# A change to a kernel

A Trainium2 kernel in raw Bass. Each change is traced through the code before it is run; then its result is given, and at the end why.

## The inputs

From the reference program:

~~~python
kernel_name = 'mk_perceiver_d1_seqx_r4_1cd5a0'
~~~

The reference program's inputs, by name, type and shape:

~~~text
x: float32 [4, 64, 256]
ctx_512: float32 [4, 1024, 128]
L0_xattn_Wq: float32 [256, 1024]
L0_xattn_Wk: float32 [128, 1024]
L0_xattn_Wv: float32 [128, 1024]
L0_xattn_Wo: float32 [1024, 256]
L0_xattn_bo: float32 [256]
L0_attn_k: float32 [2048, 256]
L0_attn_v: float32 [2048, 256]
L0_ffn_router_w: float32 [8, 256]
L0_ffn_w1: float32 [8, 256, 1024]
L0_ffn_b1: float32 [8, 1024]
L0_ffn_w2: float32 [8, 1024, 256]
L0_ffn_b2: float32 [8, 256]
~~~

## The kernel

This version passes the check below. Parts that the changes do not touch are left out, as marked.

~~~python
from contextlib import ExitStack
import concourse.bass as bass
# ... lines 3 to 14 stand in the diff
    INNER = wq.shape[1]
    HD = 64
    H = INNER // HD
    NBANK = bank_k.shape[0]
    E, _, HID = w1.shape
    CAP = int(SEQ * 2.0 / E) + 1
    TOK = B * SEQ
    NJ = TOK // P
    DC = D // P
    KC = KEYS // P
    MC = INNER // P
    NB = NBANK // P
    HC = HID // P
    TPB = H * SEQ // P
    TILES = B * TPB
    GT = 4
    GROUPS = TILES // GT
    SLOTS = 2 * CAP
    AS = NJ * SLOTS
    RING = 4
    with ExitStack() as stack:
        def sb(name, shape, dt=F32):
            return stack.enter_context(nc.sbuf_tensor(name, shape, dt))
        def sem(name):
            return stack.enter_context(nc.semaphore(name))
# ... lines 40 to 60 stand in the diff
        v_sb = sb("v_sb", [P, NB, D])
        ident = sb("ident", [P, P])
        rw_sb = sb("rw_sb", [E, D])
        rwT = sb("rwT", [P, DC, E])
        b1_sb = sb("b1_sb", [E * HC, P])
        b1T = sb("b1T", [P, E * HC])
        earlier = sb("earlier", [P, P])
        later = sb("later", [P, P])
        slot_no = sb("slot_no", [P, NJ, AS])
# ... lines 70 to 75 left out
        nmax = sb("nmax", [P, TILES])
        den = sb("den", [P, TILES])
        rden = sb("rden", [P, TILES])
# ... lines 79 to 82 left out
        lexp = sb("lexp", [P, NJ, E])
        lsum = sb("lsum", [P, NJ])
        lrec = sb("lrec", [P, NJ])
        prob = sb("prob", [P, NJ, E])
        rank_ge = sb("rank_ge", [P, NJ, E])
        rank_gt = sb("rank_gt", [P, NJ, E])
# ... lines 89 to 105 stand in the diff
        at = 0
        def carve(n):
            nonlocal at
# ... lines 109 to 115 stand in the diff
        h_in = region_t[:, 1024:1024 + 2 * HC * AS].rearrange("p (n m s) -> p n m s", n=2, m=HC)
        h_act = region_t[:, 4096:4096 + 2 * HC * AS].rearrange("p (n m s) -> p n m s", n=2, m=HC)
        fin = region_t[:, 6144:6144 + NJ * D].rearrange("p (j d) -> p j d", j=NJ)
        ps = stack.enter_context(nc.psum_tensor("ps", [P, 2, 4 * BANK], F32))
        def bank(r, n, width=BANK):
            return ps[:, r, n * BANK:n * BANK + width]
        def score_ps(g):
            return ps[:, 0, (g % 2) * KEYS:(g % 2 + 1) * KEYS]
        TURN0, TURN1, PV, MISC = range(4)
        x_in, wk_in, wq_in, wv_in, wo_in, bo_in = (sem(f"{n}_in") for n in ("x", "wk", "wq", "wv", "wo", "bo"))
        ctx_ld = [sem(f"ctx{b}_in") for b in range(B)]
        rw_in, b1_in, b2_in, k_in, v_in = (sem(f"{n}_in") for n in ("rw", "b1", "b2", "k", "v"))
        w1_in = [sem(f"w1_slot{n}_in") for n in range(RING)]
        w2_in = [sem(f"w2_slot{n}_in") for n in range(RING)]
# ... lines 130 to 134 left out
        rstd_ok = sem("rstd_ok")
        normed = sem("normed")
# ... lines 137 to 142 stand in the diff
        scored = sem("scored")
        maxed = sem("maxed")
# ... lines 145 to 147 left out
        misc_act = sem("misc_act")
# ... lines 149 to 152 left out
        x1T_ps = sem("x1T_ps")
        x1T_ok = sem("x1T_ok")
        vp_ps = sem("vp_ps")
# ... lines 156 to 173 left out
        gather_act = sem("gather_act")
        hid_ps = sem("hid_ps")
        hid_in = sem("hid_in")
# ... lines 177 to 181 left out
        y_ok = sem("y_ok")
        mixed = sem("mixed")
# ... lines 184 to 190 stand in the diff
        pair_at, pairs = {}, 0
        for g in range(STEPS):
            if g >= 2:
                pair_at["p", g - 2] = pairs
                pairs += 1
# ... lines 196 to 201 stand in the diff
            return even(kind, n) + 1
        MISC_ORDER = [("r", 0), ("r", 1), ("r", 2), ("r", 3), ("r", 4), ("v", 0), ("v", 1), ("r", 5), ("r", 6), ("r", 7)]
        misc_no = {key: n for n, key in enumerate(MISC_ORDER)}
        block = stack.enter_context(nc.Block())
        @block.sync
        def _(sp):
            def expert(e):
                n = e % RING
                if e < RING:
                    if n == 1:
                        sp.wait_ge(turned, odd("k", 3) + 1)
                    if n == 2:
                        sp.wait_ge(pv_ps, GROUPS)
                    if n == 3:
# ... lines 216 to 238 stand in the diff
            sp.dma_start(b2_bc, b2.rearrange("(a e) d -> a e d", a=1).to_broadcast([AS, E, D])).then_inc(b2_in, 16)
            expert(2)
            for e in range(RING, E):
                expert(e)
            out_v = out.rearrange("(j b) s d -> j (b s) d", j=NJ)
            for j in range(NJ):
                sp.wait_ge(fin_ok, j + 1)
                sp.dma_start(out_v[j], fin[:, j]).then_inc(out_done, 16)
            sp.wait_ge(out_done, 16 * NJ)
        @block.gpsimd
        def _(pool):
# ... lines 250 to 255 left out
            def power():
                pool.tensor_tensor(rstd[:, lo:hi], vare[:, lo:hi], mhalf[:, 0:1].to_broadcast([P, hi - lo]),
                                   ALU.pow).then_inc(rstd_ok, 1)
            link(pool.memset(mhalf[:, :], -0.5))
            link(pool.memset(ident[:, :], 0.0))
            pool.affine_select(out=ident[:, :], in_=ident[:, :], compare_op=ALU.not_equal, fill=1.0,
                               base=0, pattern=[[-1, P]], channel_multiplier=1).then_inc(consts, 1)
# ... lines 263 to 268 stand in the diff
                pool.tensor_tensor(x1[:, j], x_sb[:, j], bo_bc[:, :], ALU.add).then_inc(resid, 1)
            for m, sign, rows, cols in ((earlier, 1, slice(64, P), slice(0, 64)), (later, -1, slice(0, 64), slice(64, P))):
# ... lines 271 to 276 left out
            for j in range(NJ):
                for n in range(2):
# ... lines 279 to 284 stand in the diff
                n += 1
                if kind == "ln":
                    pool.wait_ge(var_ok, n)
                    power()
                else:
                    pool.wait_ge(var_ok, n)
                    pool.tensor_tensor(rnorm[:, lo:hi], msq[:, lo:hi], mhalf[:, 0:1], ALU.pow).then_inc(rstd_ok, 1)
        @block.tensor
# ... lines 293 to 299 stand in the diff
                    mm = pe.transpose(dst, src, idn)
                mm.then_inc(turned, 1)
            def turn_pair(u, sources):
                for half in range(2):
                    turn(u + half, [(bank(1, half)[:, n * P:(n + 1) * P], src, ident[:, :])
# ... lines 305 to 360 stand in the diff
                turn_pair(even("p", g), [[probs[:, g % 3, c * P:(c + 1) * P] for c in range(4 * half, 4 * half + 4)]
                                         for half in range(2)])
            def spread_recip(k):
                pe.wait_ge(recip, k + 1)
                n = misc_no["r", k]
                if n:
                    pe.wait_ge(misc_act, n)
                if k == 5:
                    pe.wait_ge(x1_ok, 1)
                if k == 6:
                    pe.wait_ge(x1T_ok, 1)
                for q in range(GT):
                    g = GT * k + q
                    mm = pe.transpose(bank(1, MISC)[:, q * P:(q + 1) * P], rden[:, g:g + 1].to_broadcast([P, P]), ident[:, :])
                mm.then_inc(misc_ps, 1)
# ... lines 376 to 387 stand in the diff
                if j == 0 and half == 0:
                    pe.wait_ge(wv_in, 16)
                if half == 0:
                    pe.wait_ge(attended, 4 * j + 4)
                if j == 0:
                    dst = bank(1, MISC)
                    pe.wait_ge(misc_act, misc_no["v", half])
# ... lines 395 to 407 stand in the diff
                if j == 0:
                    pe.wait_ge(misc_act, misc_no["v", 1] + 1)
                else:
                    pe.wait_ge(vp_out, 2)
                    pe.wait_ge(misc_act, len(MISC_ORDER))
                for m in range(MC):
                    mm = pe.matmul(bank(1, MISC)[:, 0:D], aT[:, m, :], wo_sb[:, m, :], start=(m == 0), stop=(m == MC - 1))
                mm.then_inc(wo_ps, 1)
            def turn_x1(j):
                pe.wait_ge(normed, NJ + j + 1)
                dst = bank(1, MISC)
                if j:
                    pe.wait_ge(x1_ok, 2)
                for c in range(DC):
                    mm = pe.transpose(dst[:, c * P:(c + 1) * P], xn[:, j, c * P:(c + 1) * P], ident[:, :])
                mm.then_inc(x1T_ps, 1)
# ... lines 424 to 439 stand in the diff
                for u in range(4):
                    for n in range(4):
                        i = 4 * u + n
                        mm = pe.transpose(bank(j, u)[:, n * P:(n + 1) * P], act_bank[:, j, i * P:(i + 1) * P], ident[:, :])
                    mm.then_inc(actT_ps, 1)
            def bank_values(j):
# ... lines 446 to 448 left out
                for i in range(NB):
                    mm = pe.matmul(bank(j, 0)[:, 0:D], actT[:, j, i, :], v_sb[:, i, :], start=(i == 0), stop=(i == NB - 1))
                mm.then_inc(bank_out, 1)
            def turn_x2(j):
                pe.wait_ge(normed, 2 * NJ + j + 1)
                for c in range(DC):
                    mm = pe.transpose(bank(j, 1)[:, c * P:(c + 1) * P], xn[:, j, c * P:(c + 1) * P], ident[:, :])
                mm.then_inc(x2T_ps, 1)
            def router(j):
                pe.wait_ge(x2T_ok, j + 1)
                for c in range(DC):
                    mm = pe.matmul(bank(j, 1)[:, D:D + E], xT[:, c, j * P:(j + 1) * P], rwT[:, c, :],
                                   start=(c == 0), stop=(c == DC - 1))
                mm.then_inc(logit_ps, 1)
            def spread_prob(j):
                pe.wait_ge(prob_ok, j + 1)
                for e in range(E):
                    mm = pe.transpose(bank(j, 2 + e // 4)[:, (e % 4) * P:(e % 4 + 1) * P],
                                      prob[:, j, e:e + 1].to_broadcast([P, P]), ident[:, :])
                mm.then_inc(spread_ps, 1)
            def gather(j):
                pe.wait_ge(own_ok, j + 1)
                for c in range(DC):
                    mm = pe.matmul(bank(j, c)[:, 0:E * SLOTS], xn[:, j, c * P:(c + 1) * P], own[:, j],
# ... lines 473 to 489 stand in the diff
                pe.wait_ge(gated_ok, e + 1)
                if e:
                    pe.wait_ge(gatedT_ok, e)
                for j in range(NJ):
                    mm = pe.transpose(bank(1, 0)[0:AS, j * P:(j + 1) * P], gated[:, e % 2, j, :], ident[:, :])
                mm.then_inc(gatedT_ps, 1)
            def expert_down(e):
                n = e % RING
                pe.wait_ge(w2_in[n], 16 * (e // RING + 1))
# ... lines 499 to 501 left out
                for m in range(HC):
                    mm = pe.matmul(bank(1, 1)[0:AS, 0:D], h_act[:, e % 2, m, :], w2_sb[n][:, m, :],
                                   start=(m == 0), stop=(m == HC - 1))
                mm.then_inc(y_ps, 1)
            def mix(e):
                pe.wait_ge(y_ok, e + 1)
                pe.wait_ge(gatedT_ok, e + 1)
                for j in range(NJ):
                    mm = pe.matmul(bank(1, 2 + j)[:, 0:D], gatedT[:, e % 2, j * P:(j + 1) * P], y_sb[:, e % 2, :],
                                   start=(e == 0), stop=(e == E - 1))
                mm.then_inc(mixed, 1)
            for g in range(STEPS):
                if g >= 2:
                    turn_probs(g - 2)
                if g in extras:
                    kind, n = extras[g]
# ... lines 518 to 537 left out
                if g == 29:
                    pe.wait_ge(misc_act, misc_no["r", 5] + 1)
# ... lines 540 to 563 left out
            for e in range(E):
                if e + 1 < E:
# ... lines 566 to 568 left out
                if e + 1 < E:
                    turn_gated(e + 1)
                expert_down(e)
# ... lines 572 to 610 stand in the diff
                        act.wait_ge(turned, odd("p", g - 3) + 1)
                    act.activation(probs[:, g % 3, :], score_ps(g), ACT.Exp, bias=nmax[:, g:g + 1],
                                   accum_out=den[:, g:g + 1]).then_inc(exped, 1)
                if g >= 6 and (g - 6) % GT == 0:
                    recip_copy((g - 6) // GT)
# ... lines 616 to 623 stand in the diff
                    act.wait_ge(pv_ps, GROUPS)
                act.activation(act_bank[:, j, :], ps[:, j, :], ACT.Square, accum_out=ssq[:, j:j + 1]).then_inc(squared, 1)
            def bank_gelu(j):
                act.wait_ge(squared, j + 1)
                act.wait_ge(rstd_ok, (3, 6)[j])
                act.activation(act_bank[:, j, :], ps[:, j, :], ACT.Gelu, scale=rnorm[:, j:j + 1]).then_inc(gelued, 1)
            def bank_turned(j):
                for u in range(2):
                    act.wait_ge(actT_ps, 4 * j + u + 1)
                    act.copy(actT[:, j, 4 * u:4 * u + 4, :], bank(j, u)).then_inc(actT_act, 1)
            def x2_turned(j):
                act.wait_ge(x2T_ps, j + 1)
                act.copy(xT[:, :, j * P:(j + 1) * P], bank(j, 1, D)).then_inc(x2T_ok, 1)
            def router_exp(j):
                act.wait_ge(lmax_ok, j + 1)
                act.activation(lexp[:, j, :], bank(j, 1)[:, D:D + E], ACT.Exp, bias=lmax[:, j:j + 1],
                               accum_out=lsum[:, j:j + 1]).then_inc(lexp_ok, 1)
# ... lines 641 to 657 stand in the diff
            bank_turned(1)
            router_exp(0)
            x2_turned(1)
            router_exp(1)
# ... lines 662 to 667 stand in the diff
                act.copy(gatedT[:, e % 2, :], bank(1, 0)[0:AS, 0:TOK]).then_inc(gatedT_ok, 1)
                for half in range(2):
                    act.wait_ge(hid_in, 2 * e + half + 1)
                    if e >= 2:
                        act.wait_ge(y_ps, e - 1)
                    act.activation(h_act[:, e % 2, 4 * half:4 * half + 4, :], h_in[:, e % 2, 4 * half:4 * half + 4, :],
                                   ACT.Gelu).then_inc(hid_ok, 1)
        @block.vector
        def _(dve):
            steps = 0
            def link(ins):
                nonlocal steps
# ... lines 680 to 688 stand in the diff
                for j in js:
                    link(dve.bn_stats(bn6[:, j, :], src[:, j, :]))
# ... lines 691 to 693 left out
                dve.tensor_scalar(vare[:, js[0]:js[-1] + 1], mv[:, js[0]:js[-1] + 1, 1], EPS, None,
                                  ALU.add).then_inc(var_ok, 1)
                return variances
            def normalise(src, js, n):
                dve.wait_ge(rstd_ok, n)
                for j in js:
                    dve.tensor_scalar(xn[:, j, :], src[:, j, :], mv[:, j, 0:1], rstd[:, j:j + 1], ALU.subtract,
# ... lines 701 to 720 stand in the diff
                b, tq = divmod(k, 2)
# ... lines 722 to 727 stand in the diff
                dve.tensor_tensor(x1[:, j, :], bank(1, MISC)[:, 0:D], x1[:, j, :], ALU.add).then_inc(x1_ok, 1)
                dve.wait_ge(x1_ok, j + 1)
            def mean_square(j):
# ... lines 731 to 733 left out
                dve.tensor_scalar(msq[:, j:j + 1], ssq[:, j:j + 1], 1.0 / NBANK, None, ALU.mult).then_inc(var_ok, 1)
# ... lines 735 to 738 left out
            def residual2(j):
                dve.wait_ge(bank_out, j + 1)
                dve.tensor_tensor(x2[:, j, :], bank(j, 0)[:, 0:D], x1[:, j, :], ALU.add).then_inc(x2_ok, 1)
                dve.wait_ge(x2_ok, j + 1)
            def router_max(j):
                dve.wait_ge(logit_ps, j + 1)
                dve.tensor_reduce(lmax[:, j:j + 1], bank(j, 1)[:, D:D + E], AX.X, ALU.max, negate=True).then_inc(lmax_ok, 1)
            def router_prob(j):
                dve.wait_ge(lexp_ok, j + 1)
                link(dve.reciprocal(lrec[:, j:j + 1], lsum[:, j:j + 1]))
                dve.tensor_scalar(prob[:, j, :], lexp[:, j, :], lrec[:, j:j + 1], None, ALU.mult).then_inc(prob_ok, 1)
            def ranks(j):
                dve.wait_ge(spread_ps, j + 1)
                for e in range(E):
                    src = bank(j, 2 + e // 4)[:, (e % 4) * P:(e % 4 + 1) * P]
                    dve.scalar_tensor_tensor(out=compared[:, 0, e, :], in0=src, scalar=prob[:, j, e:e + 1], in1=earlier[:, :],
                                             op0=ALU.is_ge, op1=ALU.mult, accum_out=rank_ge[:, j, e:e + 1])
                    last = dve.scalar_tensor_tensor(out=compared[:, 1, e, :], in0=src, scalar=prob[:, j, e:e + 1],
                                                    in1=later[:, :], op0=ALU.is_gt, op1=ALU.mult,
                                                    accum_out=rank_gt[:, j, e:e + 1])
                link(last)
                link(dve.tensor_tensor(rank[:, j, :], rank_ge[:, j, :], rank_gt[:, j, :], ALU.add))
                dve.tensor_tensor(own[:, j], slot_no[:, j:j + 1, j * SLOTS:(j + 1) * SLOTS].to_broadcast([P, E, SLOTS]),
                                  rank[:, j, :].rearrange("p (e a) -> p e a", a=1).to_broadcast([P, E, SLOTS]),
                                  ALU.is_equal).then_inc(own_ok, 1)
            for g in range(STEPS):
                if g >= 10 and (g - 10) % GT == 0:
                    scale_attended((g - 10) // GT)
                if g >= 2:
# ... lines 768 to 780 stand in the diff
                if g >= 5 and (g - 5) % GT == 0:
                    k = (g - 5) // GT
                    dve.wait_ge(exped, GT * k + GT)
                    dve.reciprocal(rden[:, GT * k:GT * k + GT], den[:, GT * k:GT * k + GT]).then_inc(recip, 1)
                if g == 25:
                    residual1(0)
                    ln2 = variance(x1, [0])
                if g == 26:
                    normalise(x1, [0], ln2)
            scale_attended(GROUPS - 2) if (STEPS - 1 - 10) // GT < GROUPS - 2 else None
            mean_square(0)
            scale_attended(GROUPS - 1)
# ... lines 793 to 800 stand in the diff
            bank_turned(1)
# ... lines 802 to 804 left out
            normalise(x2, [1], variance(x2, [1]))
# ... lines 806 to 811 stand in the diff
                for j in range(NJ):
                    last = dve.tensor_scalar(gated[:, e % 2, j, :], slot_no[:, j, :], rank[:, j, e:e + 1],
                                             prob[:, j, e:e + 1], ALU.is_equal, ALU.mult)
                last.then_inc(gated_ok, 1)
            def add_b1(e):
                for half in range(2):
                    dve.wait_ge(hid_ps, 2 * e + half + 1)
# ... lines 819 to 834 stand in the diff
                    dve.wait_ge(mixed, e - 1)
                dve.tensor_tensor(y_sb[:, e % 2, :], bank(1, 1)[0:AS, 0:D], b2_bc[:, e, :], ALU.add).then_inc(y_ok, 1)
            dve.wait_ge(mixed, E)
            for j in range(NJ):
                dve.tensor_tensor(fin[:, j, :], bank(1, 2 + j)[:, 0:D], x2[:, j, :], ALU.add).then_inc(fin_ok, 1)
# ... lines 840 to 842 left out
def kernel(**inputs):
# ... lines 844 to 849 left out
    for name in _INS:
        a = _np.ascontiguousarray(inputs[name])
        arrays[f"in_{name}_dram"] = a
        args.append(nc.dram_tensor(f"in_{name}_dram", a.shape, _mybir.dt.from_np(a.dtype), kind="ExternalInput").ap())
# ... lines 854 to 860 left out
~~~

## The check

Each version is built for the chip and then run in the instruction-level simulator with its race detector on. The run must end, and the outputs must be finite and agree with the reference within bounds. A version can fail by a data race, a semaphore race, a deadlock, NaN or inf, wrong values, a read of memory that it has not written, or a refusal by the build. The simulator fills memory that was never written with NaN and refuses most reads of bytes that still belong to an earlier tile.

## Change 1, to the kernel above

~~~diff
--- before.py
+++ after.py
@@ -3,12 +3,16 @@
 from concourse import mybir
 F32 = mybir.dt.float32
 I32 = mybir.dt.int32
+F16 = mybir.dt.float16
 ALU = mybir.AluOpType
 ACT = mybir.ActivationFunctionType
 AX = mybir.AxisListType
 P = 128
 BANK = 512
 EPS = 1e-5
+PSCALE = 256.0
+WSCALE = 256.0
+PARTS = ((0, 0), (0, 1), (1, 0))
 def perceiver_kernel(nc, x, ctx_in, wq, wk, wv, wo, bo, bank_k, bank_v, router_w, w1, b1, w2, b2, out):
     B, SEQ, D = x.shape
     KEYS, CD = ctx_in.shape[1:]
@@ -40,21 +44,19 @@
         x_sb = sb("x_sb", [P, NJ, D])
         xn = sb("xn", [P, NJ, D])
         x1 = sb("x1", [P, NJ, D])
-        x2 = sb("x2", [P, NJ, D])
         xT = sb("xT", [P, DC, TOK])
         bo_bc = sb("bo_bc", [P, D])
         region_a = sb("region_a", [P, 4096])
         wk_sb = sb("wk_sb", [P, INNER])
-        wkT = sb("wkT", [P, MC, CD])
+        region_w = sb("region_w", [P, MC * CD])
+        ctx_in32 = sb("ctx_in32", [P, 2, KC, CD])
         wv_sb = sb("wv_sb", [P, INNER])
         wo_sb = sb("wo_sb", [P, MC, D])
         region_q = sb("region_q", [P, 4096])
         region_c = sb("region_c", [P, 4096])
-        ctxT = sb("ctxT", [P, 2, KEYS])
+        region_x = sb("region_x", [P, 2 * KEYS])
         region_p = sb("region_p", [P, 3 * KEYS])
         region_t = sb("region_t", [P, 8192])
-        rb = sb("rb", [P, BANK])
-        aT = sb("aT", [P, MC, P])
         region_0 = sb("region_0", [P, 4096])
         region_1 = sb("region_1", [P, 4096])
         region_k = sb("region_k", [P, 4096])
@@ -89,17 +91,26 @@
         rank = sb("rank", [P, NJ, E])
         wq_sb = region_a[:, 0:2048].rearrange("p (c n) -> p c n", c=DC)
         qhT = region_a[:, 2048:4096].rearrange("p (m t) -> p m t", m=MC)
-        compared = region_a[:, 0:2 * E * P].rearrange("p (n e t) -> p n e t", n=2, e=E)
+        compared = region_x[:, :].rearrange("p (n e t) -> p n e t", n=2, e=E)
         oT = region_a[:, :].rearrange("p (h t) -> p h t", h=H)
-        qt = region_q[:, :].rearrange("p (b h s) -> p b h s", b=B, h=H)
-        ctx_sb = region_c[:, :].rearrange("p (b c d) -> p b c d", b=B, c=KC)
+        x2 = x_sb
+        wkT = region_w[:, :].rearrange("p (m d) -> p m d", m=MC)
+        aT = region_w[:, :].rearrange("p (m t) -> p m t", m=MC)
+        rb = wk_sb[:, 0:BANK]
+        def halves(region, n=None):
+            return region.bitcast(F16).rearrange("p (w n) -> p w n", w=2)
+        qt = halves(region_q[:, :]).rearrange("p w (b h s) -> p w b h s", b=B, h=H)
+        ctx_sb = halves(region_c[:, :]).rearrange("p w (b c d) -> p w b c d", b=B, c=KC)
+        ctxT = halves(region_x[:, :]).rearrange("p w (n k) -> p w n k", n=2)
+        w1_split = halves(region_a[:, :]).rearrange("p w (n c h) -> p w n c h", n=2, c=DC)
         probs = region_p[:, :].rearrange("p (n k) -> p n k", n=3)
         b2_bc = region_p[0:AS, 0:E * D].rearrange("p (e d) -> p e d", e=E)
-        pT = region_t[:, :].rearrange("p (n c q) -> p n c q", n=2, c=KC)
+        pT = halves(region_t[:, :]).rearrange("p w (n c q) -> p w n c q", n=2, c=KC)
         act_bank = region_t[:, 0:4096].rearrange("p (j n) -> p j n", j=NJ)
         actT = region_t[:, 4096:8192].rearrange("p (j i t) -> p j i t", j=NJ, i=NB)
         k_sb = region_1[:, :].rearrange("p (i d) -> p i d", i=NB)
-        kT = region_k[:, :].rearrange("p (c n) -> p c n", c=DC)
+        kT = halves(region_k[:, :]).rearrange("p w (c n) -> p w c n", c=DC)
+        xT_split = halves(wk_sb[:, BANK:BANK + DC * TOK]).rearrange("p w (c t) -> p w c t", c=DC)
         rings = [region_0, region_1, region_c, region_q]
         w1_sb = [r[:, 0:2048].rearrange("p (c n) -> p c n", c=DC) for r in rings]
         w2_sb = [r[:, 2048:4096].rearrange("p (m d) -> p m d", m=HC) for r in rings]
@@ -109,7 +120,7 @@
             at += n
             return region_k[:, at - n:at]
         own = carve(NJ * E * SLOTS).rearrange("p (j e s) -> p j e s", j=NJ, e=E)
-        xgT = carve(DC * E * AS).rearrange("p (c e s) -> p c e s", c=DC, e=E)
+        xgT = halves(carve(DC * E * AS)).rearrange("p w (c e s) -> p w c e s", c=DC, e=E)
         gated = carve(2 * NJ * AS).rearrange("p (n j s) -> p n j s", n=2, j=NJ)
         gatedT = carve(2 * TOK)[0:AS, :].rearrange("p (n t) -> p n t", n=2)
         y_sb = region_t[0:AS, 0:2 * D].rearrange("p (n d) -> p n d", n=2)
@@ -137,6 +148,15 @@
         turned = sem("turned")
         turn_act = sem("turn_act")
         turn_dve = sem("turn_dve")
+        wkT_ps, wkT_ok = sem("wkT_ps"), sem("wkT_ok")
+        xT_ps, xT_ok = sem("xT_ps"), sem("xT_ok")
+        small_ps, small_ok = sem("small_ps"), sem("small_ok")
+        ctx_hi = sem("ctx_hi")
+        ctx_lo = sem("ctx_lo")
+        x1T_hi = sem("x1T_hi")
+        gather_dve = sem("gather_dve")
+        w1_hi = sem("w1_hi")
+        w1_lo = sem("w1_lo")
         q_ps = sem("q_ps")
         q_act = sem("q_act")
         q_dve = sem("q_dve")
@@ -184,7 +204,7 @@
         fin_ok = sem("fin_ok")
         dve_step = sem("dve_step")
         act_step = sem("act_step")
-        SETUP = 6
+        SETUP = 2
         extras = {TPB * b + 3: ("ctx", b + 1) for b in range(B - 1)}
         extras.update({TILES - 7 + q: ("k", q) for q in range(4)})
         STEPS = TILES + 2
@@ -196,6 +216,9 @@
             if g in extras:
                 pair_at[extras[g]] = pairs
                 pairs += 1
+        def place(h):
+            m, r = divmod(h, 2)
+            return 2 * (4 * (m // 4) + 2 * (m // 2 % 2) + r) + m % 2
         def even(kind, n):
             return SETUP + 2 * pair_at[kind, n]
         def odd(kind, n):
@@ -216,23 +239,28 @@
                         sp.wait_ge(scored, TILES)
                 else:
                     sp.wait_ge(y_ps, e - RING + 1)
+                if e >= RING:
+                    sp.wait_ge(w1_lo, 2 * (e - RING + 1))
                 sp.dma_start(w1_sb[n], w1[e].rearrange("(c p) n -> p c n", p=P)).then_inc(w1_in[n], 16)
                 sp.dma_start(w2_sb[n], w2[e].rearrange("(m p) d -> p m d", p=P)).then_inc(w2_in[n], 16)
             sp.dma_start(x_sb[:, :, :], x.rearrange("(j b) s d -> (b s) j d", j=NJ)).then_inc(x_in, 16)
             sp.dma_start(wk_sb[:, :], wk).then_inc(wk_in, 16)
             sp.dma_start(wq_sb, wq.rearrange("(c p) n -> p c n", p=P)).then_inc(wq_in, 16)
             ctx_v = ctx_in.rearrange("b (p c) d -> b p c d", c=KC)
-            sp.dma_start(ctx_sb[:, 0], ctx_v[0]).then_inc(ctx_ld[0], 16)
+            sp.dma_start(ctx_in32[:, 0], ctx_v[0]).then_inc(ctx_ld[0], 16)
             sp.dma_start(rw_sb[:, :], router_w).then_inc(rw_in, 16)
             sp.dma_start(b1_sb[:, :], b1.rearrange("e (m p) -> (e m) p", p=P)).then_inc(b1_in, 16)
             sp.dma_start(bo_bc[:, :], bo.rearrange("(a d) -> a d", a=1).to_broadcast([P, D])).then_inc(bo_in, 16)
-            for b in range(1, B):
-                sp.dma_start(ctx_sb[:, b], ctx_v[b]).then_inc(ctx_ld[b], 16)
+            sp.dma_start(ctx_in32[:, 1], ctx_v[1]).then_inc(ctx_ld[1], 16)
             sp.dma_start(wv_sb[:, :], wv).then_inc(wv_in, 16)
             sp.dma_start(wo_sb[:, :, :], wo.rearrange("(m p) d -> p m d", p=P)).then_inc(wo_in, 16)
             sp.dma_start(k_sb, bank_k.rearrange("(p i) d -> p i d", i=NB)).then_inc(k_in, 16)
             sp.dma_start(v_sb[:, :, :], bank_v.rearrange("(p i) d -> p i d", i=NB)).then_inc(v_in, 16)
             expert(0)
+            for b in range(2, B):
+                sp.wait_ge(ctx_lo, b - 1)
+                sp.wait_ge(turned, 2 if b == 2 else odd("ctx", b - 2) + 1)
+                sp.dma_start(ctx_in32[:, b % 2], ctx_v[b]).then_inc(ctx_ld[b], 16)
             expert(1)
             expert(3)
             sp.wait_ge(turned, odd("p", TILES - 1) + 1)
@@ -263,6 +291,10 @@
             lo, hi = 0, NJ
             pool.wait_ge(var_ok, 1)
             power()
+            def context_lo(b):
+                pool.wait_ge(ctx_hi, b + 1)
+                pool.tensor_tensor(ctx_sb[:, 1, b], ctx_in32[:, b % 2], ctx_sb[:, 0, b], ALU.subtract).then_inc(ctx_lo, 1)
+            context_lo(0)
             pool.wait_ge(bo_in, 16)
             pool.wait_ge(x_in, 16)
             for j in range(NJ):
@@ -279,6 +311,8 @@
                     at_ = j * SLOTS + n * CAP
                     link(pool.tensor_copy(slot_no[64 * n:64 * n + 64, j, at_:at_ + CAP], count17[64 * n:64 * n + 64, :]))
             pool.sem_inc(consts, 1)
+            for b in range(1, B):
+                context_lo(b)
             n = 1
             for j, kind in ((0, "ln"), (0, "bank"), (1, "ln"), (0, "ln"), (1, "bank"), (1, "ln")):
                 lo, hi = j, j + 1
@@ -293,7 +327,7 @@
         def _(pe):
             def free_unit(u):
                 if u >= 2:
-                    pe.wait_ge((turn_act, turn_dve)[u % 2], u // 2)
+                    pe.wait_ge(turn_dve, u - 1)
             def turn(u, blocks):
                 free_unit(u)
                 for dst, src, idn in blocks:
@@ -305,56 +339,60 @@
                                     for n, src in enumerate(sources[half])])
             def turn_ctx(b, u):
                 pe.wait_ge(ctx_ld[b], 16)
-                turn_pair(u, [[ctx_sb[:, b, c] for c in range(4 * half, 4 * half + 4)] for half in range(2)])
+                turn_pair(u, [[ctx_in32[:, b % 2, c] for c in range(4 * half, 4 * half + 4)] for half in range(2)])
             pe.wait_ge(consts, 1)
             pe.wait_ge(wk_in, 16)
-            turn_pair(0, [[wk_sb[:, m * P:(m + 1) * P] for m in range(4 * half, 4 * half + 4)] for half in range(2)])
+            for m in range(MC):
+                mm = pe.transpose(bank(1, 2 + m // 4)[:, (m % 4) * P:(m % 4 + 1) * P], wk_sb[:, m * P:(m + 1) * P], ident[:, :])
+                if m % 4 == 3:
+                    mm.then_inc(wkT_ps, 1)
+            turn_ctx(0, 0)
             pe.wait_ge(normed, NJ)
-            turn(2, [(bank(1, 0)[:, (c * NJ + j) * P:(c * NJ + j + 1) * P], xn[:, j, c * P:(c + 1) * P], ident[:, :])
-                     for c in range(DC) for j in range(NJ)])
+            for c in range(DC):
+                for j in range(NJ):
+                    mm = pe.transpose(bank(0, 0)[:, (c * NJ + j) * P:(c * NJ + j + 1) * P], xn[:, j, c * P:(c + 1) * P],
+                                      ident[:, :])
+            mm.then_inc(xT_ps, 1)
             pe.wait_ge(rw_in, 16)
             pe.wait_ge(b1_in, 16)
-            turn(3, [(bank(1, 1)[:, c * E:(c + 1) * E], rw_sb[:, c * P:(c + 1) * P], ident[0:E, 0:E]) for c in range(DC)]
-                 + [(bank(1, 1)[:, 64:64 + E * HC], b1_sb[:, :], ident[0:E * HC, 0:E * HC])])
-            turn_ctx(0, 4)
+            for c in range(DC):
+                pe.transpose(bank(0, 3)[:, c * E:(c + 1) * E], rw_sb[:, c * P:(c + 1) * P], ident[0:E, 0:E])
+            pe.transpose(bank(0, 3)[:, 64:64 + E * HC], b1_sb[:, :], ident[0:E * HC, 0:E * HC]).then_inc(small_ps, 1)
             pe.wait_ge(wq_in, 16)
-            pe.wait_ge(turn_act, 2)
+            pe.wait_ge(xT_ok, 1)
             for m in range(MC):
+                if m == 6:
+                    pe.wait_ge(small_ok, 1)
                 for c in range(DC):
                     mm = pe.matmul(bank(0, m // 2)[:, (m % 2) * TOK:(m % 2 + 1) * TOK], wq_sb[:, c, m * P:(m + 1) * P],
                                    xT[:, c, :], start=(c == 0), stop=(c == DC - 1))
                 if m % 2:
                     mm.then_inc(q_ps, 1)
-            pe.wait_ge(turn_dve, 1)
+            pe.wait_ge(wkT_ok, 2)
+            pe.wait_ge(q_act, 2)
+            pe.wait_ge(q_dve, 2)
             for m in range(MC):
-                if m < 4:
-                    pe.wait_ge(q_act, 2)
-                    pe.wait_ge(q_dve, 2)
-                elif m % 2 == 0:
-                    if m == 4:
-                        pe.wait_ge(q_act, 4)
-                    else:
-                        pe.wait_ge(q_dve, 4)
+                if m in (4, 6):
+                    pe.wait_ge(q_dve, m)
                 for r in range(2):
                     b_ = 2 * (m // 2 % 2) + r
-                    mm = pe.matmul(bank(0, b_)[:, (m % 2) * TOK:(m % 2 + 1) * TOK], wkT[64 * r:64 * r + 64, m, :],
+                    mm = pe.matmul(bank(0, b_).rearrange("p (b q s) -> p b q s", b=B, q=2)[:, :, m % 2, :], wkT[64 * r:64 * r + 64, m, :],
                                    qhT[64 * r:64 * r + 64, m, :], start=True, stop=True)
                     if m % 2:
                         mm.then_inc(q_ps, 1)
             def scores(g):
                 b, t = divmod(g, TPB)
                 if g == 0:
-                    pe.wait_ge(q_act, 6)
-                    pe.wait_ge(q_dve, 6)
+                    pe.wait_ge(q_dve, 10)
                 if t == 0:
-                    u = 4 if b == 0 else even("ctx", b)
-                    pe.wait_ge(turn_act, u // 2 + 1)
-                    pe.wait_ge(turn_dve, u // 2 + 1)
+                    pe.wait_ge(turn_dve, 2 if b == 0 else odd("ctx", b) + 1)
                 if g >= 2:
                     pe.wait_ge(exped, g - 1)
-                for half in range(2):
-                    mm = pe.matmul(score_ps(g)[:, half * BANK:(half + 1) * BANK], qt[:, b, 2 * t:2 * t + 2, :],
-                                   ctxT[:, b % 2, half * BANK:(half + 1) * BANK], start=True, stop=True)
+                for qw, cw in PARTS:
+                    for half in range(2):
+                        mm = pe.matmul(score_ps(g)[:, half * BANK:(half + 1) * BANK], qt[:, qw, b, 2 * t:2 * t + 2, :],
+                                       ctxT[:, cw, b % 2, half * BANK:(half + 1) * BANK], start=(qw + cw == 0),
+                                       stop=(qw == 1))
                 mm.then_inc(scored, 1)
             def turn_probs(g):
                 pe.wait_ge(exped, g + 1)
@@ -376,12 +414,15 @@
             def attend(k, c):
                 b = k * GT // TPB
                 if c == 0:
-                    u = even("p", GT * k + GT - 1)
-                    pe.wait_ge(turn_act, u // 2 + 1)
-                    pe.wait_ge(turn_dve, u // 2 + 1)
+                    pe.wait_ge(turn_dve, odd("p", GT * k + GT - 1) + 1)
+                    pe.wait_ge(ctx_lo, b + 1)
+                    if k == 0:
+                        pe.wait_ge(wkT_ok, 2)
                     if k:
                         pe.wait_ge(attended, k)
-                mm = pe.matmul(bank(1, PV), ctx_sb[:, b, c], pT[:, k % 2, c, :], start=(c == 0), stop=(c == KC - 1))
+                for cw, pw in PARTS:
+                    mm = pe.matmul(bank(1, PV), ctx_sb[:, cw, b, c], pT[:, pw, k % 2, c, :],
+                                   start=(c == 0 and cw + pw == 0), stop=(c == KC - 1 and cw == 1))
                 if c == KC - 1:
                     mm.then_inc(pv_ps, 1)
             def values(j, half):
@@ -395,13 +436,12 @@
                 else:
                     dst = bank(1, half)
                     if half == 0:
-                        pe.wait_ge(turn_act, odd("p", TILES - 1) // 2 + 1)
-                        pe.wait_ge(turn_dve, odd("p", TILES - 1) // 2 + 1)
+                        pe.wait_ge(turn_dve, odd("p", TILES - 1) + 1)
                 for m in range(4 * half, 4 * half + 4):
                     for r in range(2):
                         h = 2 * m + r
                         mm = pe.matmul(dst[64 * r:64 * r + 64, (m % 4) * P:(m % 4 + 1) * P], wv_sb[:, h * HD:(h + 1) * HD],
-                                       oT[:, h, j * P:(j + 1) * P], start=True, stop=True)
+                                       oT[:, place(h), j * P:(j + 1) * P], start=True, stop=True)
                 mm.then_inc(misc_ps if j == 0 else vp_ps, 1)
             def project(j):
                 pe.wait_ge(wo_in, 16)
@@ -424,16 +464,17 @@
             def bank_scores(j):
                 pe.wait_ge(x1T_ok, j + 1)
                 if j == 0:
-                    pe.wait_ge(turn_act, even("k", 3) // 2 + 1)
-                    pe.wait_ge(turn_dve, even("k", 3) // 2 + 1)
+                    pe.wait_ge(turn_dve, odd("k", 3) + 1)
                     pe.wait_ge(exped, TILES)
                 else:
                     pe.wait_ge(attended, GROUPS)
                     pe.wait_ge(vp_out, 2)
-                for n in range(4):
-                    for c in range(DC):
-                        mm = pe.matmul(bank(j, n), xT[:, c, j * P:(j + 1) * P], kT[:, c, n * BANK:(n + 1) * BANK],
-                                       start=(c == 0), stop=(c == DC - 1))
+                for c in range(DC):
+                    for xw, kw in PARTS:
+                        for n in range(4):
+                            mm = pe.matmul(bank(j, n), xT_split[:, xw, c, j * P:(j + 1) * P],
+                                           kT[:, kw, c, n * BANK:(n + 1) * BANK],
+                                           start=(c == 0 and xw + kw == 0), stop=(c == DC - 1 and xw == 1))
                 mm.then_inc(bank_ps, 1)
             def turn_bank(j):
                 pe.wait_ge(gelued, j + 1)
@@ -473,17 +514,17 @@
                                    start=True, stop=True)
                     mm.then_inc(gather_ps, 1)
             def expert_up(e):
-                n = e % RING
-                pe.wait_ge(w1_in[n], 16 * (e // RING + 1))
+                pe.wait_ge(w1_lo, 2 * (e + 1))
                 if e == 0:
-                    pe.wait_ge(gather_act, NJ * DC)
+                    pe.wait_ge(gather_dve, NJ * DC)
                 if e >= 2:
                     pe.wait_ge(hid_in, 2 * (e - 1))
                 for m in range(HC):
                     for c in range(DC):
-                        mm = pe.matmul(bank(0, 2 * (e % 2) + m // 4)[:, (m % 4) * AS:(m % 4 + 1) * AS],
-                                       w1_sb[n][:, c, m * P:(m + 1) * P], xgT[:, c, e, :],
-                                       start=(c == 0), stop=(c == DC - 1))
+                        for ww, xw in PARTS:
+                            mm = pe.matmul(bank(0, 2 * (e % 2) + m // 4)[:, (m % 4) * AS:(m % 4 + 1) * AS],
+                                           w1_split[:, ww, e % 2, c, m * P:(m + 1) * P], xgT[:, xw, c, e, :],
+                                           start=(c == 0 and ww + xw == 0), stop=(c == DC - 1 and ww == 1))
                     if m % 4 == 3:
                         mm.then_inc(hid_ps, 1)
             def turn_gated(e):
@@ -572,39 +613,59 @@
             mix(E - 1)
         @block.scalar
         def _(act):
-            def copy_turned(u, dst, width=BANK):
+            def copy_turned(u, dst, scale=None):
                 act.wait_ge(turned, u + 1)
-                act.copy(dst, bank(1, 0, width)).then_inc(turn_act, 1)
-            copy_turned(0, wkT[:, 0:4, :])
-            copy_turned(2, xT[:, :, :])
-            copy_turned(4, ctxT[:, 0, 0:BANK])
+                if scale:
+                    act.mul(dst, bank(1, u % 2), scale).then_inc(turn_act, 1)
+                else:
+                    act.copy(dst, bank(1, u % 2)).then_inc(turn_act, 1)
+            def context_hi(b):
+                act.wait_ge(ctx_ld[b], 16)
+                act.copy(ctx_sb[:, 0, b], ctx_in32[:, b % 2]).then_inc(ctx_hi, 1)
+            act.wait_ge(wkT_ps, 1)
+            act.copy(wkT[:, 0:4, :], bank(1, 2)).then_inc(wkT_ok, 1)
+            act.wait_ge(xT_ps, 1)
+            act.copy(xT[:, :, :], bank(0, 0)).then_inc(xT_ok, 1)
+            for half in range(2):
+                copy_turned(half, ctxT[:, 0, 0, half * BANK:(half + 1) * BANK])
             for n in range(2):
                 act.wait_ge(q_ps, n + 1)
                 act.copy(qhT[:, 2 * n:2 * n + 2, :], bank(0, n)).then_inc(q_act, 1)
-            for n in range(2):
-                for r in range(2):
-                    act.wait_ge(q_ps, 4 + 4 * n + r + 1)
-                    act.mul(qt[:, :, 8 * n + r:8 * n + r + 3:2, :],
-                            bank(0, r).rearrange("p (h b s) -> p b h s", h=2, b=B), HD ** -0.5).then_inc(q_act, 1)
-            def misc_copy(key, dst, src=None):
+            for n in range(8):
+                act.wait_ge(q_ps, 4 + n + 1)
+                act.mul(qt[:, 0, :, 2 * n:2 * n + 2, :], bank(0, n % 4).rearrange("p (b q s) -> p b q s", b=B, q=2),
+                        HD ** -0.5).then_inc(q_act, 1)
+            context_hi(0)
+            def misc_copy(key, dst):
                 act.wait_ge(misc_ps, misc_no[key] + 1)
-                act.copy(dst, bank(1, MISC)).then_inc(misc_act, 1)
+                if key[0] == "r":
+                    act.mul(dst, bank(1, MISC), 1.0 / PSCALE).then_inc(misc_act, 1)
+                else:
+                    act.copy(dst, bank(1, MISC)).then_inc(misc_act, 1)
+            def x1_turned(j):
+                act.wait_ge(x1T_ps, j + 1)
+                act.copy(xT_split[:, 0, :, j * P:(j + 1) * P], bank(1, MISC, D)).then_inc(x1T_hi, 1)
             def recip_copy(k):
                 if k:
                     act.wait_ge(attended, k)
-                misc_copy(("r", k), rb[:, :])
+                misc_copy(("r", k), rb)
             for g in range(STEPS):
                 if g >= 2:
                     q = g - 2
                     if q % GT == 0 and q // GT >= 2:
                         act.wait_ge(pv_ps, q // GT - 1)
-                    copy_turned(even("p", q), pT[:, q // GT % 2, 0:4, (q % GT) * P:(q % GT + 1) * P])
+                    for half in range(2):
+                        copy_turned(even("p", q) + half,
+                                    pT[:, 0, q // GT % 2, 4 * half:4 * half + 4, (q % GT) * P:(q % GT + 1) * P], PSCALE)
                 if g in extras:
                     kind, n = extras[g]
+                    for half in range(2):
+                        if kind == "ctx":
+                            copy_turned(even("ctx", n) + half, ctxT[:, 0, n % 2, half * BANK:(half + 1) * BANK])
+                        else:
+                            copy_turned(even("k", n) + half, kT[:, 0, half, n * BANK:(n + 1) * BANK])
                     if kind == "ctx":
-                        copy_turned(even("ctx", n), ctxT[:, n % 2, 0:BANK])
-                    else:
-                        copy_turned(even("k", n), kT[:, 0, n * BANK:(n + 1) * BANK])
+                        context_hi(n)
                 if g < TILES:
                     act.wait_ge(maxed, g + 1)
                     if g >= 3:
@@ -616,8 +677,7 @@
                 if g in (23, 24):
                     misc_copy(("v", g - 23), aT[:, 4 * (g - 23):4 * (g - 23) + 4, :])
                 if g == 29:
-                    act.wait_ge(x1T_ps, 1)
-                    act.copy(xT[:, :, 0:P], bank(1, MISC, D)).then_inc(x1T_ok, 1)
+                    x1_turned(0)
             def bank_norm(j):
                 act.wait_ge(bank_ps, j + 1)
                 if j == 0:
@@ -641,17 +701,25 @@
             def gathered(j):
                 for c in range(DC):
                     act.wait_ge(gather_ps, DC * j + c + 1)
-                    act.copy(xgT[:, c, :, j * SLOTS:(j + 1) * SLOTS],
+                    act.copy(xgT[:, 0, c, :, j * SLOTS:(j + 1) * SLOTS],
                              bank(j, c)[:, 0:E * SLOTS].rearrange("p (e s) -> p e s", e=E)).then_inc(gather_act, 1)
+            def first_hi(e):
+                act.wait_ge(w1_in[e % RING], 16 * (e // RING + 1))
+                if e >= 2:
+                    act.wait_ge(hid_ps, 2 * (e - 1))
+                else:
+                    act.wait_ge(vp_ps, 2)
+                for c in range(DC):
+                    act.mul(w1_split[:, 0, e % 2, c], w1_sb[e % RING][:, c], WSCALE).then_inc(w1_hi, 1)
             recip_copy(GROUPS - 1)
             bank_norm(0)
             for half in range(2):
                 act.wait_ge(vp_ps, half + 1)
                 act.copy(aT[:, 4 * half:4 * half + 4, :], bank(1, half)).then_inc(vp_out, 1)
             bank_gelu(0)
+            first_hi(0)
             bank_turned(0)
-            act.wait_ge(x1T_ps, 2)
-            act.copy(xT[:, :, P:2 * P], bank(1, MISC, D)).then_inc(x1T_ok, 1)
+            x1_turned(1)
             x2_turned(0)
             bank_norm(1)
             bank_gelu(1)
@@ -662,6 +730,8 @@
             gathered(0)
             gathered(1)
             for e in range(E):
+                if e + 1 < E:
+                    first_hi(e + 1)
                 act.wait_ge(gatedT_ps, e + 1)
                 if e >= 2:
                     act.wait_ge(mixed, e - 1)
@@ -680,9 +750,14 @@
                 steps += 1
                 ins.then_inc(dve_step, 1)
                 dve.wait_ge(dve_step, steps)
-            def copy_turned(u, dst, width=BANK):
-                dve.wait_ge(turned, u + 1)
-                dve.tensor_copy(dst, bank(1, 1, width)).then_inc(turn_dve, 1)
+            def lo_part(dst, hi, src, scale=None):
+                if scale:
+                    return dve.scalar_tensor_tensor(out=dst, in0=src, scalar=scale, in1=hi, op0=ALU.mult,
+                                                    op1=ALU.subtract)
+                return dve.tensor_tensor(dst, src, hi, ALU.subtract)
+            def lo_turned(u, split, scale=None):
+                dve.wait_ge(turn_act, u + 1)
+                lo_part(split(1), split(0), bank(1, u % 2), scale).then_inc(turn_dve, 1)
             variances = 0
             def variance(src, js):
                 nonlocal variances
@@ -701,20 +776,21 @@
                                       ALU.mult).then_inc(normed, 1)
             dve.wait_ge(x_in, 16)
             normalise(x_sb, range(NJ), variance(x_sb, range(NJ)))
-            copy_turned(1, wkT[:, 4:8, :])
-            dve.wait_ge(turned, 4)
-            dve.tensor_copy(rwT[:, :, :], bank(1, 1, DC * E))
-            dve.tensor_copy(b1T[:, :], bank(1, 1)[:, 64:64 + E * HC]).then_inc(turn_dve, 1)
-            copy_turned(5, ctxT[:, 0, BANK:2 * BANK])
+            dve.wait_ge(wkT_ps, 2)
+            dve.tensor_copy(wkT[:, 4:8, :], bank(1, 3)).then_inc(wkT_ok, 1)
+            for half in range(2):
+                lo_turned(half, lambda w: ctxT[:, w, 0, half * BANK:(half + 1) * BANK])
+            dve.wait_ge(small_ps, 1)
+            dve.tensor_copy(rwT[:, :, :], bank(0, 3, DC * E))
+            dve.tensor_copy(b1T[:, :], bank(0, 3)[:, 64:64 + E * HC]).then_inc(small_ok, 1)
             for n in range(2, 4):
                 dve.wait_ge(q_ps, n + 1)
                 dve.tensor_copy(qhT[:, 2 * n:2 * n + 2, :], bank(0, n)).then_inc(q_dve, 1)
-            for n in range(2):
-                for r in range(2):
-                    dve.wait_ge(q_ps, 4 + 4 * n + 2 + r + 1)
-                    dve.tensor_scalar(qt[:, :, 8 * n + 4 + r:8 * n + 4 + r + 3:2, :],
-                                      bank(0, 2 + r).rearrange("p (h b s) -> p b h s", h=2, b=B), HD ** -0.5, None,
-                                      ALU.mult).then_inc(q_dve, 1)
+            for n in range(8):
+                dve.wait_ge(q_act, 2 + n + 1)
+                lo_part(qt[:, 1, :, 2 * n:2 * n + 2, :].rearrange("p b q s -> p b (q s)"),
+                        qt[:, 0, :, 2 * n:2 * n + 2, :].rearrange("p b q s -> p b (q s)"),
+                        bank(0, n % 4).rearrange("p (b t) -> p b t", b=B), HD ** -0.5).then_inc(q_dve, 1)
             def scale_attended(k):
                 dve.wait_ge(pv_ps, k + 1)
                 dve.wait_ge(misc_act, misc_no["r", k] + 1)
@@ -722,6 +798,20 @@
                 dve.tensor_tensor(oT[:, 8 * tq:8 * tq + 8, b * SEQ:(b + 1) * SEQ],
                                   bank(1, PV).rearrange("p (h s) -> p h s", s=SEQ),
                                   rb[:, :].rearrange("p (h s) -> p h s", s=SEQ), ALU.mult).then_inc(attended, 1)
+            def x1_lo(j):
+                dve.wait_ge(x1T_hi, j + 1)
+                lo_part(xT_split[:, 1, :, j * P:(j + 1) * P], xT_split[:, 0, :, j * P:(j + 1) * P],
+                        bank(1, MISC, D).rearrange("p (c t) -> p c t", c=DC)).then_inc(x1T_ok, 1)
+            def first_lo(e):
+                for c in range(DC):
+                    dve.wait_ge(w1_hi, DC * e + c + 1)
+                    lo_part(w1_split[:, 1, e % 2, c], w1_split[:, 0, e % 2, c], w1_sb[e % RING][:, c],
+                            WSCALE).then_inc(w1_lo, 1)
+            def gathered(j):
+                for c in range(DC):
+                    dve.wait_ge(gather_act, DC * j + c + 1)
+                    lo_part(xgT[:, 1, c, :, j * SLOTS:(j + 1) * SLOTS], xgT[:, 0, c, :, j * SLOTS:(j + 1) * SLOTS],
+                            bank(j, c)[:, 0:E * SLOTS].rearrange("p (e s) -> p e s", e=E)).then_inc(gather_dve, 1)
             def residual1(j):
                 dve.wait_ge(wo_ps, j + 1)
                 dve.wait_ge(resid, NJ)
@@ -768,13 +858,18 @@
                     q = g - 2
                     if q % GT == 0 and q // GT >= 2:
                         dve.wait_ge(pv_ps, q // GT - 1)
-                    copy_turned(odd("p", q), pT[:, q // GT % 2, 4:8, (q % GT) * P:(q % GT + 1) * P])
+                    for half in range(2):
+                        lo_turned(even("p", q) + half, lambda w: pT[:, w, q // GT % 2, 4 * half:4 * half + 4,
+                                                                   (q % GT) * P:(q % GT + 1) * P], PSCALE)
                 if g in extras:
                     kind, n = extras[g]
-                    if kind == "ctx":
-                        copy_turned(odd("ctx", n), ctxT[:, n % 2, BANK:2 * BANK])
-                    else:
-                        copy_turned(odd("k", n), kT[:, 1, n * BANK:(n + 1) * BANK])
+                    for half in range(2):
+                        if kind == "ctx":
+                            lo_turned(even("ctx", n) + half, lambda w: ctxT[:, w, n % 2, half * BANK:(half + 1) * BANK])
+                        else:
+                            lo_turned(even("k", n) + half, lambda w: kT[:, w, half, n * BANK:(n + 1) * BANK])
+                if g == 29:
+                    x1_lo(0)
                 if g < TILES:
                     dve.wait_ge(scored, g + 1)
                     dve.tensor_reduce(nmax[:, g:g + 1], score_ps(g), AX.X, ALU.max, negate=True).then_inc(maxed, 1)
@@ -793,8 +888,9 @@
             bank_turned(0)
             residual1(1)
             normalise(x1, [1], variance(x1, [1]))
+            first_lo(0)
+            x1_lo(1)
             residual2(0)
-            dve.wait_ge(x1T_ps, 1)
             normalise(x2, [0], variance(x2, [0]))
             mean_square(1)
             router_max(0)
@@ -806,6 +902,8 @@
             router_max(1)
             router_prob(1)
             ranks(1)
+            gathered(0)
+            gathered(1)
             def gate(e):
                 if e >= 2:
                     dve.wait_ge(gatedT_ps, e - 1)
@@ -819,16 +917,19 @@
                     if e >= 2:
                         dve.wait_ge(hid_ok, 2 * (e - 2) + half + 1)
                     at_ = e * HC + 4 * half
-                    dve.tensor_tensor(h_in[:, e % 2, 4 * half:4 * half + 4, :],
-                                      bank(0, 2 * (e % 2) + half)[:, 0:4 * AS].rearrange("p (m s) -> p m s", m=4),
-                                      b1T[:, at_:at_ + 4].rearrange("p (m a) -> p m a", a=1).to_broadcast([P, 4, AS]),
-                                      ALU.add).then_inc(hid_in, 1)
+                    dve.scalar_tensor_tensor(
+                        out=h_in[:, e % 2, 4 * half:4 * half + 4, :],
+                        in0=bank(0, 2 * (e % 2) + half)[:, 0:4 * AS].rearrange("p (m s) -> p m s", m=4),
+                        scalar=1.0 / WSCALE, op0=ALU.mult, op1=ALU.add,
+                        in1=b1T[:, at_:at_ + 4].rearrange("p (m a) -> p m a", a=1).to_broadcast([P, 4, AS]),
+                    ).then_inc(hid_in, 1)
             gate(0)
             add_b1(0)
             dve.wait_ge(b2_in, 16)
             for e in range(E):
                 if e + 1 < E:
                     gate(e + 1)
+                    first_lo(e + 1)
                     add_b1(e + 1)
                 dve.wait_ge(y_ps, e + 1)
                 if e >= 2:
~~~

### Trace

1. Hunks in order.
 - Constants: F16, PSCALE, WSCALE, PARTS.
 - Buffers: `x2`, `rb`, `aT` lose their own tensors; `ctx_in32` is added; `region_w` and `region_x` replace `wkT` and `ctxT`.
 - Views: `halves` gives fp16 hi/lo pairs for `qt`, `ctx_sb`, `ctxT`, `w1_split`, `pT`, `kT`, `xT_split`, `xgT`.
 - Semaphores: wkT, xT, small, ctx_hi/lo, x1T_hi, gather_dve, w1_hi/lo. SETUP goes from 6 to 2, and `place` is new.
 - SP: later contexts pass through two slots, and `expert` gains a `w1_lo` wait.
 - Pool: `context_lo`.
 - PE: new setup banks, three-part matmuls, waits on `turn_dve`.
 - ACT: writes hi parts, `x1_turned`, `first_hi`.
 - DVE: writes lo parts, `x1_lo`, `first_lo`, `gathered`, scaled `add_b1`.

2. Sizes. `MISC_ORDER` names r0 to r7, so GROUPS = 8, TILES = 32, STEPS = 34. Two attention turns per tile and the region widths fit B = 4, SEQ = 64, H = 16, KEYS = 1024, D = 256, NBANK = 2048, HID = 1024, E = 8. `qt`: 4096 fp32 columns are 8192 fp16, 4096 per half, equal to 4·16·64. `ctxT`: 2048 per half, equal to 2·1024. `pT`: 8192 per half, equal to 2·8·512. `xT_split`: 512 per half, equal to 2·256, and it ends at column 1024 of `wk_sb`. `xgT`: 1088 per half. All views match. Space: `ctx_in32` adds 8 KiB; `x2` (2), `rb` (2) and `aT` (4) go, so the net is zero.

3. Setup banks. `wkT` uses row 1 banks 2 and 3, the context turn uses row 1 banks 0 and 1, `xT` uses row 0 bank 0, and the small transposes use row 0 bank 3. Could a q matmul overwrite an unread bank? `pe.wait_ge(xT_ok, 1)` covers bank 0, and `if m == 6: pe.wait_ge(small_ok, 1)` covers bank 3. ACT copies `xT` before its unit 0 copy, and DVE has finished `normed` before it waits for `turn_act` 1. The small copies follow, so no cycle forms here.

4. The second q product. q_ps reaches 4 in the first phase; m = 1 gives 5 and 6, m = 3 gives 7 and 8, m = 7 ends at 12. ACT trip n waits for 5 + n and reads bank n % 4, which is the right bank. PE at m = 4 asks `q_dve` ≥ 4, meaning lo trips 0 and 1 (banks 0 and 1) are done; at m = 6 it asks 6, for banks 2 and 3. `scores(0)` asks 10, the last lo trip. Row half r always lands in banks of parity r, so two row tiles never share a bank. Slot 2n + m % 2 with n = 2(m // 2) + r equals `place(h)`.

5. Are accumulation groups kept apart? Scores: `start=(qw + cw == 0)`, with each half in its own bank. PARTS ends in (1, 0), so `stop=(qw == 1)` falls on the last part only. A start clears its whole bank, as the Trainium skill's PSUM page states, but the interleaved groups sit in different banks. `attend` starts only at c = 0 with part (0, 0). These hold.

6. Turn units. Unit u waits `turn_dve` ≥ u − 1, meaning lo part u − 2 is done, and that lo part itself waited for ACT's copy. For u = 2 this is 1. Bank u % 2 is therefore free of both readers, and the two readers of one bank never overlap.

7. Context slots. Batch 2 loads slot 0 after `ctx_lo` ≥ 1 and `turned` ≥ 2; batch 3 loads slot 1 after `ctx_lo` ≥ 2 and the turn of batch 1. ACT's `context_hi(2)` at step 11 waits for `ctx_ld[2]`, whose conditions were met by setup work. Pool runs `context_lo(1)` to `context_lo(3)` before the later `power` calls, and their hi parts come at steps 3, 11 and 19, before the first x1 variance at step 25. No stall there.

8. Aliases. `rb` overlays `wk_sb` columns 0 to 511, and ACT waited for `wkT_ps` 1, which covers the four transposes that read them. `aT` overlays `wkT`, whose last read precedes every score. `x2` overlays `x_sb`; `dve.wait_ge(resid, NJ)` in `residual1` orders Pool's read first. All close.

9. Step 29 now has a new pair: `x1_turned(0)` on ACT and `x1_lo(0)` on DVE. Which comes first relative to the softmax of tile 29? On DVE the printed order is `if g == 29: x1_lo(0)` and only then `if g < TILES:` with `dve.wait_ge(scored, g + 1)` and the `tensor_reduce` that increments `maxed`. `x1_lo(0)` opens with `dve.wait_ge(x1T_hi, j + 1)`, that is ≥ 1.

10. On ACT, in trip g = 29: the copies of probabilities come first; then, since 29 < 32, `act.wait_ge(maxed, g + 1)`, that is ≥ 30; then the Exp; and only later `if g == 29: x1_turned(0)`, which holds the increment of `x1T_hi`. Each DVE trip adds one to `maxed`, so trips 0 to 28 leave it at 29. The thirtieth increment is the reduce after `x1_lo(0)`.

11. Can anything else release it? `x1T_hi` is incremented only inside `x1_turned`; the other call, `x1_turned(1)`, stands after the ACT loop. `maxed` is incremented only by the DVE reduce among the printed lines. Waits on one engine's stream are taken in order: the Trainium skill's PSUM page calls the ScalarE and VectorE queues strict FIFO. So DVE holds for `x1T_hi` 1, ACT holds for `maxed` 30, and each increment lies behind the other's wait. The earlier form had ACT alone doing this copy and no DVE wait on it at step 29; the moved split creates the cycle.

12. Later places, briefly. `first_hi(0)` waits `vp_ps` 2 before writing over `oT`, which closes. In the expert loop ACT's `first_hi(e + 1)` for e ≥ 1 waits `hid_ps` 2e, from `expert_up(e - 1)`, already issued. `add_b1` divides by WSCALE once, matching the scaled hi and lo. `lo_turned` for `pT` gives a three-dimensional output with a two-dimensional bank input; whether the builder minds is not shown, and the Trainium skill does not say.

13. Weighing. The setup and steps 0 to 28 order their accesses by printed waits, so nothing certain is met before step 29. There ACT and DVE wait for each other on every schedule. A refusal over operand shapes is only possible. The forecast is a deadlock.

Verdict before the run: it deadlocks (chance of passing: 4 in 100).

### Result

The version deadlocked.

~~~text
DeadlockException: Deadlock detected!
simulate(): machine quiescent with 13 timeline(s) still parked — deadlock:
  Core 0: DVE waits for ACT, ACT waits for DVE.
  Core 0: DVE is stuck at I-2683 (TensorTensor, kernel.py:757): x1T_hi (Sem141) is 0 and must be >= 1. ACT I-2228 (TensorCopy, kernel.py:647) would add 1, but comes 2 instructions after I-2225, where ACT is stuck; 1 more instruction would add to it.
  Core 0: ACT is stuck at I-2225 (EventSemaphore, just before kernel.py:673): maxed (Sem149) is 29 and must be >= 30. DVE I-2685 (TensorReduce, kernel.py:875) would add 1, but comes 1 instruction after I-2683, where DVE is stuck; 2 more instructions would add to it.
  Core 0: SP is stuck at I-76 (DMACopy, kernel.py:244): scored (Sem148) is 3
~~~

## Trying a fix

Steps 9 to 11 found it: DVE's `x1_lo(0)` holds at `x1T_hi` 0 of 1, ACT at `maxed` 29 of 30. The SP line is cut. A repair must place the low part behind step 29's reduce; after the reciprocal, `recip` is posted too.

~~~diff
--- before.py
+++ after.py
@@ -869,6 +869,4 @@
                         else:
                             lo_turned(even("k", n) + half, lambda w: kT[:, w, half, n * BANK:(n + 1) * BANK])
-                if g == 29:
-                    x1_lo(0)
                 if g < TILES:
                     dve.wait_ge(scored, g + 1)
@@ -878,4 +876,6 @@
                     dve.wait_ge(exped, GT * k + GT)
                     dve.reciprocal(rden[:, GT * k:GT * k + GT], den[:, GT * k:GT * k + GT]).then_inc(recip, 1)
+                if g == 29:
+                    x1_lo(0)
                 if g == 25:
                     residual1(0)
~~~

The reduce now brings `maxed` to 30, so ACT runs its Exp and reaches `x1_turned(0)`; DVE then posts `x1T_ok` for `spread_recip(6)`. The chief risk is the left-out order of tensor work at step 29: it must reach `turn_x1(0)` without needing DVE's step 30. No count or space changes. In the tail, high parts precede the matching low parts without a visible cycle, but races and values there are untested, so some risk remains. Chance of passing: 85 in 100.

The patched version passed the check.

The pass confirms that, with `x1_lo(0)` behind the reduce and the reciprocal, ACT and DVE get through step 29 and the tail; the patched version was not run on a chip. The patch cures the fault with no new wait and keeps the split whole. The risk named in the forecast rested on left-out tensor lines, and their order did not block. `x1_lo(1)` needs no mend. Whether the place before the reciprocal would also do was not tested. The forecast's "must" is too strong: moving ACT's `x1_turned(0)` ahead of its wait for `maxed` would also break this cycle of two waits, though the tensor lines it would rest on are left out and it was not tested.

## Why change 1 failed

A wait can be met only if the increment it needs does not itself lie behind that wait. This follows from the code, with the strict FIFO queues of ScalarE and VectorE that the Trainium skill's PSUM page states. Before the change ACT alone copied this block, so DVE had no wait on it ahead of its reduce. By the same rule a chip would hang too (not run).

The trace in hindsight. The forecast of a deadlock was right, and steps 9 to 11 decided it. The recount agrees on 32 tiles, 34 steps, the `qt`, `ctxT`, `pT`, `xT_split` and `xgT` sizes, the zero net space, `q_ps` ending at 12 and `q_dve` at 10. Step 12's doubt over the `pT` operand shapes is settled: the build went through, and the patched version keeps those lines. Step 13's claim that nothing certain is met before step 29 agrees with both engines stopping there. Step 11 limited itself to printed increments of `maxed`, and the message names the same reduce.

To carry over. When a copy done by one engine is split so that a second engine finishes it inside loops running on both, check the new wait against every increment that its engine has still to post, in this trip or another: no increment may stand behind a wait that can be met only after that same increment, whether directly or through other engines.
